# A change to a kernel

A Trainium2 kernel in raw Bass. Each change is traced through the code before it is run; then its result is given, and at the end why.

## The kernel

This version passes the check below.

~~~python
from contextlib import ExitStack
import concourse.bass as bass
from concourse import mybir
F32 = mybir.dt.float32
I32 = mybir.dt.int32
ALU = mybir.AluOpType
ACT = mybir.ActivationFunctionType
def tri(n):
    return n * (n + 1) // 2
def build_dlrm_tower(nc, t):
    B, F = t["ids"].shape
    K = t["tbl_0"].shape[1]
    H = t["W1"].shape[0]
    DC = t["denseT"].shape[0]
    N1 = t["W_top1"].shape[1]
    N2 = t["W_top2"].shape[1]
    Q = 128 // K
    TILE = 128
    GR = TILE // Q
    HG = GR // 2
    CT = 2
    CB = CT * TILE
    CHUNKS = B // CB
    LAST = CHUNKS - 1
    QUAD = 4
    QT = GR // QUAD
    QC = CT * QT
    QH = HG // QUAD
    FH = F // 2
    LOW = 4
    NP = F + 1
    CONST = FH
    HI = tri(FH) - tri(LOW)
    ROW_AHI = FH + 1
    ROW_ALO = ROW_AHI + HI
    ROW_BLO = ROW_ALO + tri(LOW)
    ROW_BHI = ROW_BLO + tri(LOW)
    ROWS = ROW_BHI + HI
    Y_ROWS = ROW_BHI
    X_ROWS = ROWS - ROW_ALO
    COLS = NP - LOW
    HH = FH * FH
    W1N = 3 * HH + 1
    CU = -(-FH // 4)
    NX, NM = FH + 1, FH - LOW
    merged = []
    m = 0
    while m < NM:
        n = m + 1
        while n < NM and FH + 1 + tri(LOW + n + 1) - tri(LOW) <= X_ROWS - (tri(FH - m) - tri(LOW)):
            n += 1
        merged.append((m, n, FH + 1 + tri(LOW + n) - tri(LOW)))
        assert merged[-1][2] <= X_ROWS - (tri(FH - m) - tri(LOW))
        m = n
    UX, UM, UY = 0, NX, NX + NM
    UZ_X, UZ_Y, UZ_C = NX - 1, UY + NX, UY + NX + 1
    UNITS = UZ_C + CU
    def pos(f):
        return f if f < FH else f + 1
    def block(half, q):
        return (0, q, q) if half == 0 else (F - 1 - q, F - 1, F - 1 - q)
    def row(half, q):
        if half == 0:
            return ROW_ALO + tri(q) if q < LOW else ROW_AHI + tri(q) - tri(LOW)
        return ROW_BLO + tri(q) if q < LOW else ROW_BHI + tri(FH) - tri(q + 1)
    with ExitStack() as ctx:
        def sb(name, shape, dt=F32):
            return ctx.enter_context(nc.sbuf_tensor(name, shape, dt))
        def bank(name):
            return ctx.enter_context(nc.psum_tensor(name, [128, 512], F32))
        def sem(name):
            return ctx.enter_context(nc.semaphore(name))
        idx = sb("idx", [128, CT, F], I32)
        emb = sb("emb", [128, CT, NP, K])
        embT = sb("embT", [128, CT, NP, GR])
        P = sb("P", [128, 2, HG, ROWS])
        M = sb("M", [128, 2, HG, Q, NP])
        wz = sb("wz", [128, UNITS, H])
        w1 = sb("w1", [128, F, F])
        w1s = sb("w1s", [128, W1N])
        w2t = sb("w2t", [128, F, H])
        b12 = sb("b12", [128, 2])
        ident = sb("ident", [128, 128])
        wt1 = sb("wt1", [128, 3, N1])
        wt2 = sb("wt2", [128, N1 // 128, N2])
        wt3 = sb("wt3", [128, N2 // 128])
        bt = sb("bt", [128, N1 // 128 + N2 // 128])
        dense = sb("dense", [DC, B])
        yrow = sb("yrow", [1, B])
        Dbuf = sb("Dbuf", [128, F * W1N])
        D = Dbuf[:, :].rearrange("h (x c) -> h x c", x=F)
        Dsame = [D[:, :, k * HH:(k + 1) * HH].rearrange("h x (y z) -> h x y z", y=FH) for k in range(2)]
        Dab = D[:, :, 2 * HH:3 * HH].rearrange("h x (y z) -> h x y z", y=FH)
        TN = (2 * NX + NM) * CB
        assert TN <= F * W1N
        T = Dbuf[:, 0:TN].rearrange("p (j b) -> p j b", b=CB)
        TX, TM, TY = T[:, 0:NX, :], T[:, NX:NX + NM, :], T[:, NX + NM:2 * NX + NM, :]
        w2flat = w2t[:, :, :].rearrange("i x h -> i (x h)")
        TC = w2flat[:, 0:CU * CB].rearrange("p (u b) -> p u b", u=CU)
        o = CU * CB
        zs = w2flat[:, o:o + 2 * CB].rearrange("p (z b) -> p z b", z=2)
        o += 2 * CB
        h1 = w2flat[:, o:o + N1 // 128 * CB].rearrange("p (m b) -> p m b", b=CB)
        o += N1 // 128 * CB
        h2 = w2flat[:, o:o + N2 // 128 * CB].rearrange("p (m b) -> p m b", b=CB)
        assert o + N2 // 128 * CB <= F * H
        stY = sb("stY", [128, NX + 1, Y_ROWS])
        stX = sb("stX", [128, NX + NM, X_ROWS])
        stM = stX[:, NX:NX + NM, :]
        stC = sb("stC", [128, CU, 128])
        psT = [bank(f"psT{i}") for i in range(4)]
        psZ = bank("psZ")
        psH = [bank(f"psH{i}") for i in range(2)]
        psO = bank("psO")
        w_in = sem("w_in")
        w2_in = [sem(f"w2_in{i}") for i in range(2)]
        mlp_in = sem("mlp_in")
        idx_in = [sem(f"idx_in{i}") for i in range(CT)]
        gathered = [sem(f"gathered{i}") for i in range(CT)]
        slot_free = sem("slot_free")
        ones_set = sem("ones_set")
        ident_in = sem("ident_in")
        transposed = sem("transposed")
        prepared = sem("prepared")
        moments = sem("moments")
        kept = sem("kept")
        x_kept = sem("x_kept")
        crossed = sem("crossed")
        z_done = sem("z_done")
        z_kept = sem("z_kept")
        h1_done = sem("h1_done")
        h1_kept = sem("h1_kept")
        h2_done = sem("h2_done")
        h2_kept = sem("h2_kept")
        y_done = sem("y_done")
        y_kept = sem("y_kept")
        stored = sem("stored")
        w1_sym = sem("w1_sym")
        d_done = sem("d_done")
        d_kept = sem("d_kept")
        st_step = sem("st_step")
        wz_done = sem("wz_done")
        wz_kept = sem("wz_kept")
        cross_zero = sem("cross_zero")
        ALL = slice(0, CB)
        def tile_w(i):
            return slice(i * TILE, i * TILE + TILE)
        staged = {}
        block_ = ctx.enter_context(nc.Block())
        assert W1N <= 512
        wz_sets = []
        for stage, unit, n, rows in ((stY, UY, NX + 1, Y_ROWS), (stX, UX, NX + NM, X_ROWS), (stC, UZ_C, CU, 128)):
            wz_sets += [(stage, a, unit + a, min(4, n - a), rows) for a in range(0, n, 4)]
        Y_SETS = -(-(NX + 1) // 4)
        @block_.sync
        def _(sp):
            for i in range(CT):
                sp.dma_start(idx[:, i, :], t["ids"][i * TILE:(i + 1) * TILE, :]).then_inc(idx_in[i], 16)
            sp.dma_start(w2t[:, 0:FH, :], t["W2t"][:, 0:FH, :]).then_inc(w2_in[0], 16)
            sp.dma_start(w2t[:, FH:F, :], t["W2t"][:, FH:F, :]).then_inc(w2_in[1], 16)
            sp.dma_start(ident[:, :], t["ident"]).then_inc(ident_in, 16)
            sp.dma_start(wt1[:, 0:2, :], t["W_top1"][0:2 * H, :].rearrange("(c p) n -> p c n", p=H)).then_inc(mlp_in, 16)
            sp.dma_start(wt1[0:DC, 2, :], t["W_top1"][2 * H:2 * H + DC, :]).then_inc(mlp_in, 16)
            sp.dma_start(wt2[:, :, :], t["W_top2"].rearrange("(c p) n -> p c n", p=128)).then_inc(mlp_in, 16)
            sp.dma_start(wt3[:, :], t["W_top3p"]).then_inc(mlp_in, 16)
            sp.dma_start(bt[:, :], t["b_top"]).then_inc(mlp_in, 16)
            sp.dma_start(dense[:, :], t["denseT"]).then_inc(mlp_in, 16)
            with sp.Fori(0, CHUNKS - 1) as c:
                for i in range(CT):
                    sp.wait_ge(gathered[i], c * (16 * F) + 16 * F)
                    sp.dma_start(idx[:, i, :],
                                 t["ids"][bass.ds(c * CB + (CB + i * TILE), TILE), :]).then_inc(idx_in[i], 16)
            sp.wait_ge(y_kept, LAST + CT)
            sp.dma_start(t["y"], yrow[:, :]).then_inc(stored, 16)
            sp.wait_ge(stored, 16)
        @block_.gpsimd
        def _(pool):
            def gather(c, first):
                for i in range(CT):
                    if not first:
                        pool.wait_ge(idx_in[i], 16 * c + 16)
                        pool.wait_ge(transposed, CT * c - (CT - 1 - i))
                        pool.sem_inc(slot_free, 1)
                    else:
                        pool.wait_ge(idx_in[i], 16)
                    for f in range(F):
                        pool.indirect_dma_start(
                            out=emb[:, i, pos(f), :], out_offset=None, in_=t[f"tbl_{f}"],
                            in_offset=bass.IndirectOffsetOnAxis(ap=idx[:, i, f:f + 1], axis=0),
                        ).then_inc(gathered[i], 16)
            gather(0, True)
            with pool.Fori(1, CHUNKS) as c:
                gather(c, False)
        @block_.vector
        def _(dve):
            steps = [0]
            def step(ins):
                steps[0] += 1
                ins.then_inc(st_step, 1)
            def settle():
                dve.wait_ge(st_step, steps[0])
            dve.wait_ge(w_in, 32)
            wsame = [w1s[:, k * HH:(k + 1) * HH].rearrange("i (y z) -> i y z", y=FH) for k in range(2)]
            wab = w1s[:, 2 * HH:3 * HH].rearrange("i (y z) -> i y z", y=FH)
            for out, y, z in ((wsame[0], 0, 0), (wsame[1], FH, FH), (wab, 0, FH)):
                step(nc.vector.tensor_tensor(out, w1[:, y:y + FH, z:z + FH],
                                             w1[:, z:z + FH, y:y + FH].rearrange("i z y -> i y z"), ALU.add))
            settle()
            w1flat = w1[:, :, :].rearrange("i y z -> i (y z)")
            for k in range(2):
                first = k * FH * (F + 1)
                step(nc.vector.tensor_copy(w1s[:, k * HH:k * HH + HH:FH + 1],
                                           w1flat[:, first:first + (FH - 1) * (F + 1) + 1:F + 1]))
            nc.vector.tensor_copy(w1s[:, 3 * HH:W1N], b12[:, 0:1]).then_inc(w1_sym, 1)
            nc.vector.memset(emb[:, :, CONST, :], 1.0).then_inc(ones_set, 1)
            for out in (stY, stX, stC, M):
                step(nc.vector.memset(out[:], 0.0))
            settle()
            def places(half, q, own, low_cols, stage, r0, unit0):
                lo, hi, s = block(half, q)
                h0 = half * FH
                if own:
                    f0, f1 = (LOW if not low_cols else 0, FH - 1) if half == 0 else \
                             (FH, F - 1 if low_cols else F - 1 - LOW)
                    a, b = (s, f1) if half == 0 else (f0, s)
                else:
                    f0, f1 = (FH, F - 1) if half == 0 else (0, FH - 1)
                    a, b = f0, f1
                r = row(half, q) - r0
                def out(a, b, lo_, hi_):
                    return stage[:, unit0 + a - f0:unit0 + b + 1 - f0, r + lo_ - lo:r + hi_ + 1 - lo]
                def t1(a, b, lo, hi):
                    return Dsame[half][:, a:b + 1, s - h0, lo - h0:hi + 1 - h0]
                def t2(a, b, lo, hi):
                    if own:
                        return Dsame[half][:, s, a - h0:b + 1 - h0, lo - h0:hi + 1 - h0]
                    if half == 0:
                        return Dab[:, s, lo:hi + 1, a - FH:b + 1 - FH].rearrange("h p j -> h j p")
                    return Dab[:, s, a:b + 1, lo - FH:hi + 1 - FH]
                def t3(a, b, lo, hi):
                    if own:
                        v = Dsame[half][:, lo:hi + 1, s - h0, a - h0:b + 1 - h0]
                    elif half == 0:
                        v = Dab[:, lo:hi + 1, s, a - FH:b + 1 - FH]
                    else:
                        v = Dab[:, lo:hi + 1, a:b + 1, s - FH]
                    return v.rearrange("h p j -> h j p")
                past = (a + 1, b) if half == 0 else (a, b - 1)
                less = (lo, hi - 1) if half == 0 else (lo + 1, hi)
                return out, t1, t2, t3, (a, b), past, (lo, hi), less, s
            def two_terms(rules):
                for rule in rules:
                    out, t1, t2, _, cols, past, pairs, _, s = places(*rule)
                    if rule[2]:
                        step(nc.vector.tensor_copy(out(s, s, *pairs), t1(s, s, *pairs)))
                        cols = past
                    if cols[1] >= cols[0]:
                        step(nc.vector.tensor_tensor(out(*cols, *pairs), t1(*cols, *pairs), t2(*cols, *pairs), ALU.add))
            def add_third(rules):
                for rule in rules:
                    out, _, _, t3, cols, _, _, less, _ = places(*rule)
                    if rule[1] > 0:
                        step(nc.vector.tensor_tensor(out(*cols, *less), out(*cols, *less), t3(*cols, *less), ALU.add))
            own_a = [(0, q, True, False, stM, 0, 0) for q in range(LOW, FH)] + \
                    [(0, q, True, True, stX, ROW_ALO, 0) for q in range(LOW)]
            a_b = [(0, q, False, True, stY, 0, 1) for q in range(FH)]
            own_b = [(1, q, True, True, stY, 0, 1) for q in range(LOW)] + \
                    [(1, q, True, False, stM, ROW_ALO, 0) for q in range(LOW, FH)]
            b_a = [(1, q, False, True, stX, ROW_ALO, 0) for q in range(FH)]
            dve.wait_ge(d_kept, FH)
            two_terms(own_a)
            for rule in a_b:
                out, _, t2, t3, cols, _, _, less, s = places(*rule)
                step(nc.vector.tensor_copy(out(*cols, s, s), t2(*cols, s, s)))
                if rule[1] > 0:
                    step(nc.vector.tensor_tensor(out(*cols, *less), t2(*cols, *less), t3(*cols, *less), ALU.add))
            settle()
            add_third(own_a)
            step(nc.vector.tensor_copy(stY[:, 0, 0:FH], D[:, 0:FH, 3 * HH]))
            step(nc.vector.tensor_copy(stY[:, 0, CONST:CONST + 1], b12[:, 1:2]))
            step(nc.vector.tensor_copy(stY[:, NX, CONST:CONST + 1], b12[:, 0:1]))
            for q in range(FH):
                r = row(0, q)
                step(nc.vector.tensor_copy(stY[:, NX, r:r + q + 1], wsame[0][:, q, 0:q + 1]))
                r = row(1, q) - ROW_ALO
                step(nc.vector.tensor_copy(stX[:, CONST, r:r + q + 1], wsame[1][:, FH - 1 - q, FH - 1 - q:FH]))
            for m in range(4):
                n = len(range(m, FH, 4))
                step(nc.vector.tensor_copy(stC[:, 0:n, 32 * m:32 * m + FH],
                                           wab[:, :, m:m + 4 * (n - 1) + 1:4].rearrange("h a u -> h u a")))
            dve.wait_ge(d_kept, F)
            for rule in a_b:
                out, t1, _, _, cols, _, pairs, _, _ = places(*rule)
                step(nc.vector.tensor_tensor(out(*cols, *pairs), out(*cols, *pairs), t1(*cols, *pairs), ALU.add))
            two_terms(own_b)
            step(nc.vector.tensor_copy(stY[:, 1:NX, CONST], D[:, FH:F, 3 * HH]))
            two_terms(b_a)
            settle()
            add_third(own_b[:LOW])
            settle()
            staged["Y"] = steps[0]
            add_third(own_b[LOW:])
            add_third(b_a)
            settle()
            staged["X"] = steps[0]
            nc.vector.memset(TC[:, :, :], 0.0).then_inc(cross_zero, 1)
            def tile_of(c, i, first):
                dve.wait_ge(gathered[i], c * (16 * F) + 16 * F)
                if first and i == 0:
                    dve.wait_ge(ones_set, 1)
                nc.vector.transpose(embT[:, i, :, :].rearrange("p a b -> p (a b)"),
                                    emb[:, i, :, :].rearrange("p a b -> p (a b)")).then_inc(transposed, 1)
                dve.wait_ge(transposed, c * CT + i + 1)
                for hf in range(2):
                    n = i * 2 + hf
                    if not (first and n < 2):
                        dve.wait_ge(moments, QC * c + QH * (n - 1))
                    g0, g1 = hf * HG, hf * HG + HG
                    nc.vector.tensor_copy(P[:, hf, :, 0:FH + 1],
                                          embT[:, i, 0:FH + 1, g0:g1].rearrange("p f r -> p r f"))
                    for q4 in range(Q):
                        s = slice(32 * q4, 32 * q4 + 32)
                        nc.vector.tensor_copy(M[s, hf, :, q4, :],
                                              embT[s, i, :, g0:g1].rearrange("p f r -> p r f"))
                    for half in range(2):
                        for q in range(FH):
                            lo, hi, s = (pos(x) for x in block(half, q))
                            n = hi - lo + 1
                            r = row(half, q)
                            last = nc.vector.tensor_tensor(
                                P[:, hf, :, r:r + n], embT[:, i, lo:hi + 1, g0:g1].rearrange("p f r -> p r f"),
                                embT[:, i, s:s + 1, g0:g1].rearrange("p f r -> p r f").to_broadcast([128, HG, n]),
                                ALU.mult)
                    last.then_inc(prepared, 1)
            def cross(c, n0, n1):
                dve.wait_ge(kept, QC * c + n1 * QT)
                if isinstance(c, int) and c == 0:
                    dve.wait_ge(cross_zero, 1)
                b = slice(n0 * TILE, n1 * TILE)
                for m in range(4):
                    n = len(range(m, FH, 4))
                    j = 1 + m
                    ins = nc.vector.tensor_copy(TC[32 * m:32 * m + FH + 1, 0:n, b],
                                                TY[0:FH + 1, j:j + 4 * (n - 1) + 1:4, b])
                ins.then_inc(crossed, 1)
            tile_of(0, 0, True)
            tile_of(0, 1, True)
            cross(0, 0, CT)
            with dve.Fori(1, LAST) as c:
                for i in range(CT):
                    tile_of(c, i, False)
                cross(c, 0, CT)
            for i in range(CT):
                tile_of(LAST, i, False)
                cross(LAST, i, i + 1)
        @block_.tensor
        def _(pe):
            pe.wait_ge(w1_sym, 1)
            for x in range(F):
                if x % FH == 0:
                    pe.wait_ge(w2_in[x // FH], 16)
                if x >= 4:
                    pe.wait_ge(d_kept, x - 3)
                nc.tensor.matmul(psT[x % 4][:, 0:W1N], w2t[:, x, :], w1s[:, :],
                                 start=True, stop=True).then_inc(d_done, 1)
            pe.wait_ge(ident_in, 16)
            for n, (stage, a, _, units, rows) in enumerate(wz_sets):
                pe.wait_ge(st_step, staged["Y" if n < Y_SETS else "X"])
                if n >= 2:
                    pe.wait_ge(wz_kept, n - 1)
                for k in range(units):
                    last = nc.tensor.transpose(psH[n % 2][0:rows, k * H:k * H + H], stage[:, a + k, :], ident[:, :])
                last.then_inc(wz_done, 1)
            def moments_of(c, tiles=range(CT)):
                for n in range(2 * tiles[0], 2 * tiles[-1] + 2):
                    pe.wait_ge(prepared, 2 * CT * c + n + 1)
                    for m in range(QH):
                        k = n * QH + m
                        if not (isinstance(c, int) and k < 2):
                            pe.wait_ge(kept, QC * c + k - 1)
                        for g in range(QUAD):
                            r = m * QUAD + g
                            cols = slice(g * Q * COLS, (g + 1) * Q * COLS)
                            nc.tensor.matmul(psT[k % 2][0:Y_ROWS, cols], P[:, n % 2, r, 0:Y_ROWS],
                                             M[:, n % 2, r, :, LOW:NP], start=True, stop=True)
                            last = nc.tensor.matmul(psT[2 + k % 2][0:X_ROWS, cols], P[:, n % 2, r, ROW_ALO:ROWS],
                                                    M[:, n % 2, r, :, 0:COLS], start=True, stop=True)
                        last.then_inc(moments, 1)
            z2_units = [(UX + u, X_ROWS, TX[0:X_ROWS, u, :]) for u in range(FH)]
            z2_units += [(UM + u, X_ROWS, TM[0:X_ROWS, u, :]) for u in range(NM)]
            z2_units += [(UY + u, Y_ROWS, TY[0:Y_ROWS, u, :]) for u in range(NX)]
            z1_units = [(UZ_Y, Y_ROWS, TY[0:Y_ROWS, 0, :]), (UZ_X, X_ROWS, TX[0:X_ROWS, CONST, :])]
            z1_units += [(UZ_C + u, 128, TC[:, u, :]) for u in range(CU)]
            z2_half = len(z2_units) // 2
            def z2_first(turn, w, quads):
                pe.wait_ge(kept, quads)
                for n, (unit, rows, rhs) in enumerate(z2_units[:z2_half]):
                    nc.tensor.matmul(psZ[:, CB + w.start:CB + w.stop], wz[0:rows, unit, :], rhs[:, w],
                                     start=(n == 0), stop=False)
            def z2_second(turn, w):
                for n, (unit, rows, rhs) in enumerate(z2_units[z2_half:], z2_half):
                    nc.tensor.matmul(psZ[:, CB + w.start:CB + w.stop], wz[0:rows, unit, :], rhs[:, w],
                                     start=False, stop=(n == len(z2_units) - 1))
            def z1_of(turn, w):
                pe.wait_ge(crossed, turn + 1)
                for n, (unit, rows, rhs) in enumerate(z1_units):
                    last = nc.tensor.matmul(psZ[:, w], wz[0:rows, unit, :], rhs[:, w],
                                            start=(n == 0), stop=(n == len(z1_units) - 1))
                last.then_inc(z_done, 1)
            def layer1(c, w, b0):
                pe.wait_ge(z_kept, c + 1)
                if not (isinstance(c, int) and c == 0):
                    pe.wait_ge(h2_kept, N2 // 128 * c)
                for m in range(N1 // 128):
                    out = psH[m // 2][:, m % 2 * CB + w.start:m % 2 * CB + w.stop]
                    cols = slice(m * 128, m * 128 + 128)
                    nc.tensor.matmul(out, wt1[:, 0, cols], zs[:, 0, w], start=True, stop=False)
                    nc.tensor.matmul(out, wt1[:, 1, cols], zs[:, 1, w], start=False, stop=False)
                    nc.tensor.matmul(out, wt1[0:DC, 2, cols], dense[:, bass.ds(b0, w.stop - w.start)],
                                     start=False, stop=True).then_inc(h1_done, 1)
            def layer2(c, w):
                for m in range(N2 // 128):
                    for k in range(N1 // 128):
                        if m == 0:
                            pe.wait_ge(h1_kept, N1 // 128 * c + max(k + 1, 2))
                        last = nc.tensor.matmul(psH[0][:, m * CB + w.start:m * CB + w.stop],
                                                wt2[:, k, m * 128:m * 128 + 128], h1[:, k, w], start=(k == 0), stop=(k == N1 // 128 - 1))
                    last.then_inc(h2_done, 1)
            def layer3(c, w):
                pe.wait_ge(h2_kept, N2 // 128 * c + N2 // 128)
                if not (isinstance(c, int) and c == 0):
                    pe.wait_ge(y_kept, c)
                for k in range(N2 // 128):
                    last = nc.tensor.matmul(psO[0:1, w], wt3[:, k:k + 1], h2[:, k, w],
                                            start=(k == 0), stop=(k == N2 // 128 - 1))
                last.then_inc(y_done, 1)
            pe.wait_ge(d_kept, F)
            pe.wait_ge(wz_kept, len(wz_sets))
            pe.wait_ge(mlp_in, 6 * 16)
            moments_of(0)
            z2_first(0, ALL, QC)
            z2_second(0, ALL)
            z1_of(0, ALL)
            def round_(turn, tiles, w, quads, before, w_before, b0_before):
                moments_of(turn, tiles)
                layer1(before, w_before, b0_before)
                z2_first(turn, w, quads)
                layer2(before, w_before)
                z2_second(turn, w)
                layer3(before, w_before)
                z1_of(turn, w)
            def mlp(turn, w, b0):
                layer1(turn, w, b0)
                layer2(turn, w)
                layer3(turn, w)
            round_(1, range(CT), ALL, 2 * QC, 0, ALL, 0)
            with pe.Fori(2, LAST) as c:
                round_(c, range(CT), ALL, QC * c + QC, c - 1, ALL, c * CB - CB)
            round_(LAST, range(1), tile_w(0), QC * LAST + QT, LAST - 1, ALL, CB * (LAST - 1))
            for i in range(1, CT):
                mlp(LAST + i - 1, tile_w(i - 1), CB * LAST + (i - 1) * TILE)
                moments_of(LAST, range(i, i + 1))
                z2_first(LAST + i, tile_w(i), QC * LAST + QT * (i + 1))
                z2_second(LAST + i, tile_w(i))
                z1_of(LAST + i, tile_w(i))
            mlp(LAST + CT - 1, tile_w(CT - 1), B - TILE)
        @block_.scalar
        def _(act):
            act.dma_start(w1[:, :, :], t["W1"]).then_inc(w_in, 16)
            act.dma_start(b12[:, :], t["b12"]).then_inc(w_in, 16)
            for x in range(F):
                act.wait_ge(d_done, x + 1)
                nc.scalar.activation(D[:, x, :], psT[x % 4][:, 0:W1N], ACT.Copy).then_inc(d_kept, 1)
            for n, (_, _, unit, units, rows) in enumerate(wz_sets):
                act.wait_ge(wz_done, n + 1)
                nc.scalar.activation(wz[0:rows, unit:unit + units, :],
                                     psH[n % 2][0:rows, 0:units * H].rearrange("p (u h) -> p u h", h=H),
                                     ACT.Copy).then_inc(wz_kept, 1)
            def keep_moments(c, tiles=range(CT)):
                for k in range(QT * tiles[0], QT * tiles[-1] + QT):
                    act.wait_ge(moments, QC * c + k + 1)
                    b = slice(k * QUAD * Q, (k + 1) * QUAD * Q)
                    Y, X = (ps[:, 0:QUAD * Q * COLS].rearrange("p (x j) -> p j x", j=COLS)
                            for ps in (psT[k % 2], psT[2 + k % 2]))
                    nc.scalar.activation(T[0:X_ROWS, 0:COLS, b], X[0:X_ROWS, :, :], ACT.Copy).then_inc(x_kept, 1)
                    nc.scalar.activation(TY[0:Y_ROWS, :, b], Y[0:Y_ROWS, NM:COLS, :], ACT.Copy)
                    act.wait_ge(x_kept, QC * c + k + 1)
                    for m0, m1, rows in merged:
                        last = nc.scalar.activation(TM[0:rows, m0:m1, b], Y[0:rows, m0:m1, :], ACT.Copy)
                    last.then_inc(kept, 1)
            def keep_z(c, w):
                act.wait_ge(z_done, c + 1)
                nc.scalar.activation(zs[:, :, w], psZ[:, :].rearrange("p (z b) -> p z b", z=2)[:, :, w],
                                     ACT.Copy).then_inc(z_kept, 1)
            def keep_mlp(c, w, b0):
                for m in range(N1 // 128):
                    act.wait_ge(h1_done, N1 // 128 * c + m // 2 * 2 + 2)
                    nc.scalar.activation(h1[:, m, w], psH[m // 2][:, m % 2 * CB + w.start:m % 2 * CB + w.stop], ACT.Relu,
                                         bias=bt[:, m:m + 1]).then_inc(h1_kept, 1)
                act.wait_ge(h2_done, N2 // 128 * c + N2 // 128)
                for m in range(N2 // 128):
                    nc.scalar.activation(h2[:, m, w], psH[0][:, m * CB + w.start:m * CB + w.stop], ACT.Relu,
                                         bias=bt[:, N1 // 128 + m:N1 // 128 + m + 1]).then_inc(h2_kept, 1)
                act.wait_ge(y_done, c + 1)
                nc.scalar.activation(
                    yrow[0:1, bass.ds(b0, w.stop - w.start)].rearrange("o (t q r) -> o t r q", q=Q, r=GR),
                    psO[0:1, w].rearrange("o (t r q) -> o t r q", q=Q, r=GR), ACT.Copy).then_inc(y_kept, 1)
            act.wait_ge(mlp_in, 6 * 16)
            act.wait_ge(st_step, staged["X"])
            keep_moments(0)
            keep_z(0, ALL)
            with act.Fori(1, LAST) as c:
                keep_moments(c)
                keep_mlp(c - 1, ALL, c * CB - CB)
                keep_z(c, ALL)
            keep_moments(LAST, range(1))
            keep_mlp(LAST - 1, ALL, CB * (LAST - 1))
            keep_z(LAST, tile_w(0))
            for i in range(1, CT):
                keep_mlp(LAST + i - 1, tile_w(i - 1), CB * LAST + (i - 1) * TILE)
                keep_moments(LAST, range(i, i + 1))
                keep_z(LAST + i, tile_w(i))
            keep_mlp(LAST + CT - 1, tile_w(CT - 1), B - TILE)
def kernel(**inputs):
    import numpy as np
    import concourse.bacc as bacc
    from concourse.bass_utils import run_bass_kernel_spmd
    B, F = inputs["ids"].shape
    K = inputs["tbl_0"].shape[1]
    Q, GR = 128 // K, 128 // (128 // K)
    a = {f"tbl_{f}": inputs[f"tbl_{f}"] for f in range(F)}
    a["ids"] = inputs["ids"]
    a["denseT"] = inputs["dense_ctx"].reshape(B // 128, Q, GR, -1).transpose(3, 0, 2, 1).reshape(-1, B)
    a["W1"] = inputs["L0_rec_W1"]
    a["W2t"] = inputs["L0_rec_W2"].transpose(1, 2, 0)
    a["b12"] = np.stack([inputs["L0_rec_b1"], inputs["L0_rec_b2"]], axis=1)
    a["W_top1"] = inputs["W_top1"]
    a["W_top2"] = inputs["W_top2"]
    a["W_top3p"] = inputs["W_top3"].reshape(-1, 128).T
    a["b_top"] = np.concatenate([inputs["b_top1"].reshape(-1, 128), inputs["b_top2"].reshape(-1, 128)]).T
    a["ident"] = np.eye(128, dtype=np.float32)
    a = {k: np.ascontiguousarray(v) for k, v in a.items()}
    nc = bacc.Bacc("TRN2", target_bir_lowering=False, num_devices=1)
    t = {k: nc.dram_tensor(f"in_{k}", v.shape, mybir.dt.from_np(v.dtype), kind="ExternalInput").ap()
         for k, v in a.items()}
    t["y"] = nc.dram_tensor("out_y", (1, B), F32, kind="ExternalOutput").ap()
    build_dlrm_tower(nc, t)
    r = run_bass_kernel_spmd(nc, [{f"in_{k}": v for k, v in a.items()}], core_ids=[0])
    return r.results[0]["out_y"].reshape(B, 1)
~~~

## The check

Each version is built for the chip and then run in the instruction-level simulator with its race detector on. The run must end, and the outputs must be finite and agree with the reference within bounds. A version can fail by a data race, a semaphore race, a deadlock, NaN or inf, wrong values, a read of memory that it has not written, or a refusal by the build. The simulator fills memory that was never written with NaN and refuses most reads of bytes that still belong to an earlier tile.

## Change 1, to the kernel above

~~~diff
--- before.py
+++ after.py
@@ -73,8 +73,9 @@
         idx = sb("idx", [128, CT, F], I32)
         emb = sb("emb", [128, CT, NP, K])
         embT = sb("embT", [128, CT, NP, GR])
-        P = sb("P", [128, 2, HG, ROWS])
-        M = sb("M", [128, 2, HG, Q, NP])
+        HT = 2 * CT
+        P01 = sb("P01", [128, 2, HG, ROWS])
+        M = sb("M", [128, HT, HG, Q, NP])
         wz = sb("wz", [128, UNITS, H])
         w1 = sb("w1", [128, F, F])
         w1s = sb("w1s", [128, W1N])
@@ -104,10 +105,16 @@
         o += N1 // 128 * CB
         h2 = w2flat[:, o:o + N2 // 128 * CB].rearrange("p (m b) -> p m b", b=CB)
         assert o + N2 // 128 * CB <= F * H
-        stY = sb("stY", [128, NX + 1, Y_ROWS])
-        stX = sb("stX", [128, NX + NM, X_ROWS])
+        SY, SX = (NX + 1) * Y_ROWS, (NX + NM) * X_ROWS
+        staging = sb("staging", [128, SY + SX + CU * 128])
+        stY = staging[:, 0:SY].rearrange("h (u r) -> h u r", r=Y_ROWS)
+        stX = staging[:, SY:SY + SX].rearrange("h (u r) -> h u r", r=X_ROWS)
         stM = stX[:, NX:NX + NM, :]
-        stC = sb("stC", [128, CU, 128])
+        stC = staging[:, SY + SX:SY + SX + CU * 128].rearrange("h (u r) -> h u r", u=CU)
+        PN = HG * ROWS
+        assert HT == 4 and TN + PN <= F * W1N and PN <= SY + SX + CU * 128
+        P = [P01[:, 0, :, :], P01[:, 1, :, :], Dbuf[:, TN:TN + PN].rearrange("p (r n) -> p r n", r=HG),
+             staging[:, 0:PN].rearrange("p (r n) -> p r n", r=HG)]
         psT = [bank(f"psT{i}") for i in range(4)]
         psZ = bank("psZ")
         psH = [bank(f"psH{i}") for i in range(2)]
@@ -213,7 +220,7 @@
                                            w1flat[:, first:first + (FH - 1) * (F + 1) + 1:F + 1]))
             nc.vector.tensor_copy(w1s[:, 3 * HH:W1N], b12[:, 0:1]).then_inc(w1_sym, 1)
             nc.vector.memset(emb[:, :, CONST, :], 1.0).then_inc(ones_set, 1)
-            for out in (stY, stX, stC, M):
+            for out in (staging, M):
                 step(nc.vector.memset(out[:], 0.0))
             settle()
             def places(half, q, own, low_cols, stage, r0, unit0):
@@ -313,23 +320,23 @@
                 dve.wait_ge(transposed, c * CT + i + 1)
                 for hf in range(2):
                     n = i * 2 + hf
-                    if not (first and n < 2):
-                        dve.wait_ge(moments, QC * c + QH * (n - 1))
+                    if not first:
+                        dve.wait_ge(moments, QC * c - QC + QH * (n + 1))
                     g0, g1 = hf * HG, hf * HG + HG
-                    nc.vector.tensor_copy(P[:, hf, :, 0:FH + 1],
+                    nc.vector.tensor_copy(P[n][:, :, 0:FH + 1],
                                           embT[:, i, 0:FH + 1, g0:g1].rearrange("p f r -> p r f"))
                     for q4 in range(Q):
                         s = slice(32 * q4, 32 * q4 + 32)
-                        nc.vector.tensor_copy(M[s, hf, :, q4, :],
+                        nc.vector.tensor_copy(M[s, n, :, q4, :],
                                               embT[s, i, :, g0:g1].rearrange("p f r -> p r f"))
                     for half in range(2):
                         for q in range(FH):
                             lo, hi, s = (pos(x) for x in block(half, q))
-                            n = hi - lo + 1
+                            w = hi - lo + 1
                             r = row(half, q)
                             last = nc.vector.tensor_tensor(
-                                P[:, hf, :, r:r + n], embT[:, i, lo:hi + 1, g0:g1].rearrange("p f r -> p r f"),
-                                embT[:, i, s:s + 1, g0:g1].rearrange("p f r -> p r f").to_broadcast([128, HG, n]),
+                                P[n][:, :, r:r + w], embT[:, i, lo:hi + 1, g0:g1].rearrange("p f r -> p r f"),
+                                embT[:, i, s:s + 1, g0:g1].rearrange("p f r -> p r f").to_broadcast([128, HG, w]),
                                 ALU.mult)
                     last.then_inc(prepared, 1)
             def cross(c, n0, n1):
@@ -344,6 +351,7 @@
                                                 TY[0:FH + 1, j:j + 4 * (n - 1) + 1:4, b])
                 ins.then_inc(crossed, 1)
             tile_of(0, 0, True)
+            dve.wait_ge(wz_done, len(wz_sets))
             tile_of(0, 1, True)
             cross(0, 0, CT)
             with dve.Fori(1, LAST) as c:
@@ -381,10 +389,10 @@
                         for g in range(QUAD):
                             r = m * QUAD + g
                             cols = slice(g * Q * COLS, (g + 1) * Q * COLS)
-                            nc.tensor.matmul(psT[k % 2][0:Y_ROWS, cols], P[:, n % 2, r, 0:Y_ROWS],
-                                             M[:, n % 2, r, :, LOW:NP], start=True, stop=True)
-                            last = nc.tensor.matmul(psT[2 + k % 2][0:X_ROWS, cols], P[:, n % 2, r, ROW_ALO:ROWS],
-                                                    M[:, n % 2, r, :, 0:COLS], start=True, stop=True)
+                            nc.tensor.matmul(psT[k % 2][0:Y_ROWS, cols], P[n][:, r, 0:Y_ROWS],
+                                             M[:, n, r, :, LOW:NP], start=True, stop=True)
+                            last = nc.tensor.matmul(psT[2 + k % 2][0:X_ROWS, cols], P[n][:, r, ROW_ALO:ROWS],
+                                                    M[:, n, r, :, 0:COLS], start=True, stop=True)
                         last.then_inc(moments, 1)
             z2_units = [(UX + u, X_ROWS, TX[0:X_ROWS, u, :]) for u in range(FH)]
             z2_units += [(UM + u, X_ROWS, TM[0:X_ROWS, u, :]) for u in range(NM)]
~~~

### Trace

1. The hunks in order.
 - Allocation: `HT = 2 * CT`; `P` becomes `P01` (two halves); `M` grows from 2 halves to `HT` = 4.
 - Staging: `stY`, `stX` and `stC` become views of one tensor `staging`. `P` becomes a list of two `P01` halves, `Dbuf[:, TN:TN + PN]` and `staging[:, 0:PN]`.
 - The memset loop covers `(staging, M)`.
 - `tile_of`: the moments wait changes, buffers are indexed by `n`, and the width is renamed `w`.
 - A new `dve.wait_ge(wz_done, len(wz_sets))` stands between the two first tiles.
 - `moments_of` reads `P[n]` and `M[:, n, ...]`.

2. Shapes. They are not printed. The DVE transpose and `32 * q4` fit K = 32, so Q = 4, GR = 32, HG = 16, QH = 4, QT = 8, QC = 16. `W1N <= 512` allows FH up to 13. With F = 26: W1N = 508, HI = 81, ROW_ALO = 95, ROW_BHI = 115, ROWS = 196, Y_ROWS = 115, X_ROWS = 101, NX = 14, NM = 9, CU = 4. Then TN = 37*256 = 9472, PN = 16*196 = 3136 and TN+PN = 12608, against F*W1N = 13208. SY = 15*115 = 1725, SX = 23*101 = 2323 and stC takes 512, together 4560 >= 3136. All three parts of the new assert hold at these shapes. F = 24 would give 8704+2704 = 11408 against 10392 and trip it. The shape is inferred, so some doubt stays.

3. Space. `M` grows by 2*16*4*27 words = 13824 bytes, and the other tensors keep their size. With N1 = 512 and N2 = 256 the words per partition are idx 52, emb 1728, embT 1728, P01 6272, M 6912, wz 5376, w1 676, w1s 508, w2t 3328, b12 2, ident 128, wt1 1536, wt2 1024, wt3 and bt 8, Dbuf 13208 and staging 4560. That makes 47046 words, or 188184 bytes, plus 8 bytes per row of B for `dense` and `yrow`. At B = 2048 it is 204568, under the about 208 KiB usable that the Trainium skill's SBUF page gives. At B = 4096 it would be 220952, over the limit, where the old version would fit. B is not printed, so this remains a residual risk.

4. Views. Does any user of `stY`, `stX` or `stC` need a tensor handle? The uses are slices such as `stage[:, unit0 + a - f0:...]`, `stY[:, 1:NX, CONST]` and `stage[:, a + k, :]`, all of which an access pattern supports. Only the memset used `out[:]`, and it now names the real tensors `staging` and `M`. Row strides change nothing in the partition dimension. `stC` splits exactly, 512 = 4*128. `P[n][:, r, 0:Y_ROWS]` is a plain two-dimensional stationary operand of 115 columns, and `ROW_ALO:ROWS` has 101. Both are legal.

5. Zeros. `M` needs its off-diagonal blocks zero for all four `n`. The memset covers the whole enlarged tensor, and the `settle()` after it orders it before any write to `M[s, n, :, q4, :]`. Each tile rewrites only the blocks with partition group q4 in column q4, so the zeros survive.
 `P[n]` has no memset. Columns 0..13 come from the copy. The low and high rows of half 0 fill 95..104 and 14..94, and those of half 1 fill 105..114 and 115..195. All 196 are written before `prepared`, so stale D or staging values are not read.

6. `P[2]` in Dbuf. Who touches columns 9472..12607 earlier? ACT writes D through `nc.scalar.activation(D[:, x, :], ...)`, and DVE has passed `dve.wait_ge(d_kept, F)`. The DVE reads of D all come from steps that finish at the `settle()` before `staged["X"] = steps[0]`. PE never reads D. Later ACT writes go to `T`, which ends at 9472 with `TY` its last part. The ranges do not meet.

7. `P[3]` in staging. PE reads the stages in the `wz_sets` transposes, while DVE writes `P[3]` in `tile_of(0, 1, True)`. The new wait needs the last `wz_done`. The counts are ceil(15/4) = 4, ceil(23/4) = 6 and 1, so 11 sets, each with one increment on its last transpose. The skill's TensorE page says MATMULs start and complete in program order, so count 11 covers every earlier stage read. `P[3]` is first written at n = 3, after that wait. The DVE writes to staging were settled.
 Can this wait deadlock? PE needs `staged["X"]`, already reached, and `wz_kept` from ACT. ACT serves the sets right after the D copies and waits for nothing from `tile_of`. `w2_in` and `ident_in` come from independent DMAs. Count 11 is reached. ACT also waits on `wz_done`, but only PE increments it and nobody clears it.

8. Moments waits. Chunk 0 has no waits, and each n writes its own buffer for the first time. At c = 1, n = 0: `QC * c - QC + QH * (n + 1)` = 4, the end of half 0 of chunk 0. At n = 3 it is 16, the end of half 3. At c = 2, n = 1 it is 24 = 16 + 8, half 1 of chunk 1. At LAST, n = 3 it is 16*LAST, all of chunk LAST-1. These are exactly the last readers of `P[n]` and `M[:, n]`. The increment sits on the second matmul of the fourth pair, so in-order completion covers the group.

9. Does dropping the wait inside a chunk expose `embT`? The transpose of chunk c into `embT[:, i]` follows DVE reads in chunk c-1. Between them `cross(c-1, 0, CT)` waits `kept` >= 16*(c-1)+16, which follows all moments of that chunk, which follow all four `prepared` increments. Those reads are therefore finished. At LAST, tile 1's earlier reads belong to LAST-1 and are covered by the same cross. The read after the transpose has `dve.wait_ge(transposed, c * CT + i + 1)`.

10. TY and TC. ACT's `keep_moments(c+1)` overwrites `TY` that `cross(c)` reads. PE passes `pe.wait_ge(crossed, turn + 1)` in `z1_of` before it issues the next `moments_of`, so ACT cannot get a new moment before cross has finished. In the LAST chunk the halves use separate columns. `cross(c)` overwriting `TC` waits on `kept` of chunk c, which PE reaches only after `z1_of(c-1)`. Neither chain used the removed wait.

11. The name `n`. The old inner loop reused `n` as a width. It is now `w`, so `P[n]` keeps 0..3 through the products. `moments_of` takes n in 0..3 from `2 * tiles[0]`, and LAST with `range(1, 2)` gives 2 and 3, matching the writers' `i * 2 + hf`. `st_step` is two increments shorter, and both staged values are computed from `steps[0]`, so PE and ACT follow. `psT` turns still go by k with `kept`, unchanged.

12. Weighing. No race, stall or stale read was found. The riskiest new access is the DVE write of `P[3]` over the staging that PE transposes, closed by `dve.wait_ge(wz_done, len(wz_sets))`. What remains is the unprinted B and F, which decide the space and the assert. The forecast is a pass.

Verdict before the run: it passes the check (chance of passing: 87 in 100).

### Result

The version passed the check.

## Why change 1 passed

A near version produced NaN or inf:

~~~text
NonfiniteError: psH0 has 17920 nan elements, 30.434782608695656%
~~~

From that version to this one:

~~~diff
--- before.py
+++ after.py
@@ -107,13 +107,13 @@
         assert o + N2 // 128 * CB <= F * H
         SY, SX = (NX + 1) * Y_ROWS, (NX + NM) * X_ROWS
-        stage = sb("stage", [128, SY + SX + CU * 128])
-        stY = stage[:, 0:SY].rearrange("h (u r) -> h u r", r=Y_ROWS)
-        stX = stage[:, SY:SY + SX].rearrange("h (u r) -> h u r", r=X_ROWS)
+        staging = sb("staging", [128, SY + SX + CU * 128])
+        stY = staging[:, 0:SY].rearrange("h (u r) -> h u r", r=Y_ROWS)
+        stX = staging[:, SY:SY + SX].rearrange("h (u r) -> h u r", r=X_ROWS)
         stM = stX[:, NX:NX + NM, :]
-        stC = stage[:, SY + SX:SY + SX + CU * 128].rearrange("h (u r) -> h u r", u=CU)
+        stC = staging[:, SY + SX:SY + SX + CU * 128].rearrange("h (u r) -> h u r", u=CU)
         PN = HG * ROWS
         assert HT == 4 and TN + PN <= F * W1N and PN <= SY + SX + CU * 128
         P = [P01[:, 0, :, :], P01[:, 1, :, :], Dbuf[:, TN:TN + PN].rearrange("p (r n) -> p r n", r=HG),
-             stage[:, 0:PN].rearrange("p (r n) -> p r n", r=HG)]
+             staging[:, 0:PN].rearrange("p (r n) -> p r n", r=HG)]
         psT = [bank(f"psT{i}") for i in range(4)]
         psZ = bank("psZ")
@@ -221,5 +221,5 @@
             nc.vector.tensor_copy(w1s[:, 3 * HH:W1N], b12[:, 0:1]).then_inc(w1_sym, 1)
             nc.vector.memset(emb[:, :, CONST, :], 1.0).then_inc(ones_set, 1)
-            for out in (stage, M):
+            for out in (staging, M):
                 step(nc.vector.memset(out[:], 0.0))
             settle()
~~~

The easiest place to break was the zero fill of the merged staging tensor. The sets loop in `build_dlrm_tower`, `for stage, unit, n, rows in (...)`, runs after the allocations and before the engine bodies, and leaves `stage` bound to `stC`. In the near version `for out in (stage, M)` therefore cleared only the `stC` view. This version calls the tensor `staging`, a name that no loop rebinds, so `nc.vector.memset(out[:], 0.0)` clears all of it. The `P` list was built before the loop and kept the right tensor in both.

The message fits to the element. 17920 at 30.43% makes 58880 = 115 * 512, the first set: four units of `stY`, `Y_ROWS` = 115, H = 128. Unit 0 gets only rows 0 to 13 written, leaving 101. Units 1 to 3 miss rows 0 to 12, which is 39. 140 * 128 = 17920.

The deciding rule is Python's late lookup of a rebound name, shown by the code; the check's NaN fill made it visible. The kernel before the change zeroed `stY`, `stX` and `stC` by their own names.

The rest holds too: `dve.wait_ge(wz_done, len(wz_sets))` orders `P[3]` after the transposes, and the moments wait names each buffer's last reader.

On a chip. No chip run of this version is shown, and a pass in the simulator leaves that open.

The trace in hindsight. The forecast was right. Steps 6 to 9 decided it: the two borrowed regions, the eleven sets and the moments counts, all correct on recount. 

Step 4 noted that the memset names `staging` and `M`, but did not ask whether a later loop rebinds such a name. Step 5 traced the zeros of `M` and not those of the staging units, where the near version failed.

Step 2 inferred the shapes. The near version's message supports 115 rows and H = 128, and the pass settles that the asserts hold and the tensors fit at the test's B. Whether a larger B would fit is not run.

To carry over. When several buffers become views of one new tensor, check that no loop or assignment in the enclosing function rebinds the new name before the engine bodies look it up, and trace the zero fill to the words that no later write covers.
